# A change to a kernel

A Trainium2 kernel in raw Bass. Each change is traced through the code before it is run; then its result is given, and at the end why.

## The inputs

From the reference program:

~~~python
kernel_name = 'mk_conv_preact_d2_conv_nhwc512_r2_d96499'
~~~

The reference program's inputs, by name, type and shape:

~~~text
x: float32 [8, 48, 48, 256]
L0_conv_W_in: float32 [256, 1024]
L0_conv_conv_k: float32 [3, 3, 1, 512]
L0_conv_W_xproj: float32 [512, 40]
L0_conv_W_dt: float32 [8, 512]
L0_conv_b_dt: float32 [512]
L0_conv_A_log: float32 [16]
L0_conv_Dskip: float32 [512]
L0_conv_W_dtN: float32 [512, 16]
L0_conv_b_dtN: float32 [16]
L0_conv_ln_g: float32 [512]
L0_conv_ln_b: float32 [512]
L0_conv_W_out: float32 [512, 256]
L0_conv_b_out: float32 [256]
L1_conv_W: float32 [256, 256]
L1_conv_b: float32 [256]
~~~

## The kernel

This version passes the check below. Parts that the changes do not touch are left out, as marked.

~~~python
import itertools
from contextlib import ExitStack
import concourse.bass as bass
from concourse import mybir
F32 = mybir.dt.float32
BF16 = mybir.dt.bfloat16
ALU = mybir.AluOpType
ACT = mybir.ActivationFunctionType
B, H, W, C = 8, 48, 48, 256
D, NS, RANK = 512, 16, 8
GROUP = 8
P = 128
CH, DC = C // P, D // P
ROWS = 8
T = ROWS * W
K = H // ROWS
NT = T // P
HW = H * W
HALO = (ROWS + 2) * W
WP = W + 2
TAPS = 3
LN_EPS = GN_EPS = 1e-5
C_ROW = NS
DT_ROW = 2 * NS
XP_ROWS = DT_ROW + RANK
NWORK = 2
NHT = NT
PIECE = 4
NPIECE = NS // PIECE
BSLOTS = 3
NCOPY = 12
NCS = 1 + NS - NCOPY
PRE, PRE2, POST, L1, TIN, GN1 = "pre", "pre2", "post", "l1", "tin", "gn1"
L1_SLOTS = {1: ((0, 9),), 2: ((1, 1), (2, 9)), 3: ((3, 1), (4, 9)), 4: ((5, 1),)}
L1_AT = {kc: k for k, taken in L1_SLOTS.items() for kc, _ in taken}
TO_STEP = {1: 4, 9: 13}
TIN_CHUNKS = {2: (0, 1), 3: (2, 3), 4: (4, 5)}
TIN_STEPS = (6, 8)
Q = 32
NQ = P // Q
STEPS = NQ * 3
NBT = T * DC // 512
Y_LAG = 1
NTD = NT - 1
OWN = (8, 10, 11,)
NWT = NS - len(OWN)
CUT = 1024
FAR = 1e30
LEAST = 1e-28
STEP_GROUPS = {
# ... lines 51 to 68 left out
    for kc, a in L1_SLOTS.get(k, ()):
# ... lines 70 to 74 left out
        kc = TIN_CHUNKS[k][TIN_STEPS.index(s)]
# ... lines 76 to 98 left out
def following(b, k):
    return (b, k + 1) if k < K - 1 else (b + 1, 0)
# ... lines 101 to 114 left out
TURNS = bank_turns()
def turn(b, k, name):
    back = 0
    while k < 0:
        k, back = k + K, back + 1
    if isinstance(b, int):
        return TURNS.get((b - back, k, name))
    known = {i: TURNS[i - back, k, name] for i in range(1, B - 1) if (i - back, k, name) in TURNS}
    bank, last = known[B - 2]
    growth = last - known[B - 3][1]
    assert all(known[i] == (bank, last - (B - 2 - i) * growth) for i in known)
    assert last - (B - 3) * growth >= 0
    return bank, b * growth + (last - (B - 2) * growth)
def vssm_lif_kernel(nc, x, w_in, conv_k, w_xproj, w_dt, b_dt, a_log, dskip, w_dtn, b_dtn, ln_g, ln_b,
                    w_out, b_out, w1, b1, out):
    ctx = ExitStack()
    with ctx:
        def sb(name, shape, dt=F32):
            return ctx.enter_context(nc.sbuf_tensor(name, shape, dt))
        def sem(name):
            return ctx.enter_context(nc.semaphore(name))
# ... lines 136 to 154 left out
        w1t = sb("w1t", [P, CH, C])
        w1s = sb("w1s", [P, CH, C])
        b1c = sb("b1c", [P, CH])
        b1s = sb("b1s", [P, CH])
        half_neg = sb("half_neg", [P, 4])
        far = sb("far", [P, DC])
        img = sb("img", [P, 2, CH, HW])
        volt = sb("volt", [P, CH, HW])
# ... lines 163 to 173 left out
        st = sb("st", [P, 3, DC, T])
        a0 = sb("a0", [P, DC, NS])
        carry = sb("carry", [P, DC, NS])
        cs = sb("cs", [P, DC, NS])
        y = sb("y", [P, 2, NT, D])
        zs = xb
        ob = sb("ob", [P, CH, T])
# ... lines 181 to 188 left out
        gn_mv = [sb(f"gn_mv{w}", [P, CH, 2]) for w in range(2)]
        gn_mu = [sb(f"gn_mu{w}", [P, CH]) for w in range(2)]
        gn_dm = [sb(f"gn_dm{w}", [P, CH]) for w in range(2)]
        gn_sq = [sb(f"gn_sq{w}", [P, CH]) for w in range(2)]
        gn_dv = [sb(f"gn_dv{w}", [P, CH]) for w in range(2)]
        gn_ve = [sb(f"gn_ve{w}", [P, CH]) for w in range(2)]
        gn_rs = [sb(f"gn_rs{w}", [P, CH]) for w in range(2)]
        gn_mr = [sb(f"gn_mr{w}", [P, CH]) for w in range(2)]
        gn_nb = [sb(f"gn_nb{w}", [P, CH]) for w in range(2)]
        decay = ctx.enter_context(nc.psum_tensor("decay", [P, DC, T], F32))
        ht = ctx.enter_context(nc.psum_tensor("ht", [P, NHT, 512], F32))
        work = ctx.enter_context(nc.psum_tensor("work", [P, NWORK, 512], F32))
        brow = nc.dram_tensor("brow", [NS, T], F32).ap()
# ... lines 202 to 208 left out
        emptied = [sem(f"work_bank{i}_emptied") for i in range(NWORK)]
# ... lines 210 to 212 left out
        s_gdv = [sem(f"gn{w}_by_dve") for w in range(2)]
# ... lines 214 to 224 left out
        s_u = sem("scan_input_ready")
        s_scan0 = sem("first_scan_parts_done")
        s_scan = sem("scans_done")
# ... lines 228 to 232 left out
        s_carry = sem("carry_saved")
        s_cs = sem("carry_decayed")
# ... lines 235 to 237 left out
        s_yn = sem("y_normed")
        s_yz = sem("y_gated")
        s_w1s = sem("w1_scaled")
        s_volt = sem("membrane_steps")
        s_spike = sem("spikes_added")
        s_out = sem("out_tile_stored")
        s_edge = sem("xn_edge_zeroed")
        s_hold = {e: sem(f"{e}_wait_held") for e in ("pool", "act", "dve", "sp", "pe")}
        block = ctx.enter_context(nc.Block())
        def need(eng, s, value):
            if not isinstance(value, int) or value > 0:
                eng.wait_ge(s, value)
        def hold(name, eng, b):
            if not isinstance(b, int):
                eng.sem_inc(s_hold[name], 1)
        def await_filled(eng, b, k, name):
            at = turn(b, k, name)
            if at is not None:
                eng.wait_ge(filled[at[0]], at[1] + 1)
                return at[0]
        def await_emptied(eng, b, k, name):
            at = turn(b, k, name)
            if at is not None:
                eng.wait_ge(emptied[at[0]], at[1] + 1)
        def claim(pe, b, k, name):
            i, before = turn(b, k, name)
            need(pe, emptied[i], before)
            return i
        def piece_slot(k, p):
            return (NPIECE * k + p) % BSLOTS
        def piece_turn(b, k, p):
            return b * (NPIECE * K // BSLOTS) + (NPIECE * k + p) // BSLOTS
        def flat(v):
            return v.rearrange("p c t -> p (c t)")
        def weighings(q, n):
            return q * NWT + sum(m not in OWN for m in range(n))
        def img_par(b, d=0):
            return (b + d + 2) % 2
        def walk(eng, iteration):
            for k in range(2, K):
                iteration(-1, k)
            for k in range(K):
                iteration(0, k)
            with eng.Fori(1, B - 1, 1) as b:
                for k in range(K):
                    iteration(b, k)
            for k in range(K):
                iteration(B - 1, k)
            for k in range(L1_AT[K - 1] + 1):
                iteration(B, k)
# ... lines 288 to 291 left out
            def load(dst, src):
                sp.dma_start(dst, src, allow_slow_non_contiguous=True).then_inc(s_w, 16)
            def load_x(b, kc, d):
                before = {0: 4 - K, 1: 2, 2: 2, 3: 3, 4: 3, 5: 4}[kc]
                await_filled(sp, b, before, f"ti{(kc - 1) % K}_1")
                sp.dma_start(xin[:, :, :], x_v[b + d, kc].rearrange("(m p) c -> p m c", p=P)).then_inc(s_xin, 16)
# ... lines 298 to 316 left out
            def store(b, kc):
                await_emptied(sp, b, L1_AT[kc], f"to{kc}_1")
                sp.dma_start(out_v[b - 1, kc].rearrange("(m p) c -> p m c", p=P),
                             ot[:, :, :]).then_inc(s_out, 16)
            def copy_rows(b, k, c):
                await_emptied(sp, b, k, f"xh{c}")
                hold("sp", sp, b)
                await_filled(sp, b, k if c > 1 else k - 1, f"cv{(c - 2) % DC}")
                hold("sp", sp, b)
                for g in range(NQ):
                    for dy in range(TAPS):
                        sp.dma_start(tri[dy * Q:(dy + 1) * Q, c % 2, g, :, :],
                                     xhp[g * Q:(g + 1) * Q, c % 3, dy:dy + ROWS, :]).then_inc(s_tri[c], 16)
            def write_rows(b, k):
                q1 = b * K + k + 1
                await_emptied(sp, b, k, "dn")
                if "main" in does(b, k):
                    sp.wait_ge(s_bbc[piece_slot(k, NPIECE - 1)], 16 * (piece_turn(b, k, NPIECE - 1) + 1))
                hold("sp", sp, b)
                sp.dma_start(brow, xp[0:NS, :]).then_inc(s_brow, 16)
                sp.wait_ge(s_brow, 16 * (q1 + 1))
                hold("sp", sp, b)
            def load_piece(b, k, p):
                g = (b * K + k) * NPIECE + p
                need(sp, s_u, PIECE * (g + 1 - BSLOTS))
                hold("sp", sp, b)
                rows = brow[p * PIECE:(p + 1) * PIECE, :].rearrange("(o n) t -> o (n t)", o=1)
                i = piece_slot(k, p)
                sp.dma_start(bbc[:, i, :, :].rearrange("p n t -> p (n t)"),
                             rows.to_broadcast([P, PIECE * T])).then_inc(s_bbc[i], 16)
# ... lines 347 to 377 left out
        N_W = (1 + TAPS * TAPS + 4 + 1 + 6 + 1 + 2) * 16
        @block.gpsimd
        def _(pool):
# ... lines 381 to 383 left out
            g.memset(far[:, :], FAR)
            g.memset(xhp[:, :, :, :], 0.0)
            g.memset(volt[:, :, :], 0.0)
            g.memset(ident[:, :], 0.0)
            g.memset(group_mean[:, :], 1.0 / GROUP).then_inc(s_set_pool, 1)
            pool.wait_ge(s_set_pool, 1)
            g.affine_select(out=ident[:, :], in_=ident[:, :], compare_op=ALU.not_equal, fill=1.0, base=0,
# ... lines 391 to 408 left out
            def scale_input(w, e, b, k):
                await_emptied(pool, b, k, f"gv{w}")
                g.tensor_tensor(gn_rs[w][:, :], gn_ve[w][:, :], half_neg[:, 0:CH], ALU.pow).then_inc(s_gpl[w], 1)
                pool.wait_ge(s_gpl[w], e * 3 + 1)
                g.tensor_tensor(gn_mr[w][:, :], gn_mu[w][:, :], gn_rs[w][:, :], ALU.mult).then_inc(s_gpl[w], 1)
                pool.wait_ge(s_gpl[w], e * 3 + 2)
                hold("pool", pool, b)
                g.tensor_scalar(gn_nb[w][:, :], gn_mr[w][:, :], -1.0, 0.0, ALU.mult, ALU.add).then_inc(s_gpl[w], 1)
            def zero_edges(b, k):
                k1 = (k + 1) % K
                if k1 in (0, K - 1):
                    await_filled(pool, b, k - 1, f"z{DC - 1}")
                    hold("pool", pool, b)
                    edge = slice(0, W) if k1 == 0 else slice(HALO - W, HALO)
                    g.memset(xn[:, k1 % 3, :, edge], 0.0).then_inc(s_edge, 1)
            def scan_input(b, k, n, ahead):
                kq = (k + ahead) % K
                bq = b + (k + ahead) // K
                i = (b * K + k + ahead) * NS + n
                j = (kq * NS + n) % 3
                p = n // PIECE
                if n % PIECE == 0:
                    pool.wait_ge(s_bbc[piece_slot(kq, p)], 16 * (piece_turn(bq, kq, p) + 1))
                need(pool, s_ht, NT * (i - 2))
                if n == 0:
                    await_emptied(pool, b, k, f"cv{DC - 1}")
                kk, nn = (kq, n - 3) if n >= 3 else (kq - 1, n - 3 + NS)
                if 0 <= kk < K - 1:
                    saved(bq * (K - 1) + kk, nn)
                slot = st[:, j, :, :]
                u = g.tensor_tensor(slot, xc[:, kq % 2, :, :],
                                    bbc[:, piece_slot(kq, p), n % PIECE, :].unsqueeze(1).to_broadcast([P, DC, T]),
                                    ALU.mult)
                if kq > 0:
                    u.then_inc(s_ux, 1)
                    pool.wait_ge(s_ux, (bq * (K - 1) + kq - 1) * NS + n + 1)
                    pool.wait_ge(s_cs, (bq * (K - 1) + kq - 1) * NCS + 1 + max(0, n - NCOPY + 1))
                    g.tensor_tensor(st[:, j, :, 0], st[:, j, :, 0], cs[:, :, n], ALU.add).then_inc(s_u, 1)
                else:
                    u.then_inc(s_u, 1)
            def saved(e, n):
                if n < NCOPY:
                    pool.wait_ge(s_carry, e * NCOPY + n + 1)
                else:
                    pool.wait_ge(s_cs, e * NCS + 1 + n - NCOPY + 1)
            def save_carry(b, k, n):
                last = st[:, (k * NS + n) % 3, :, T - 1]
                pool.wait_ge(s_scan, (b * K + k) * NS + n + 1)
                if n < NCOPY:
                    hold("pool", pool, b)
                    g.tensor_copy(carry[:, :, n], last).then_inc(s_carry, 1)
                else:
                    g.tensor_tensor(cs[:, :, n], last, a0[:, :, n], ALU.mult).then_inc(s_cs, 1)
            def decay_carry(b, k):
                e = b * (K - 1) + k
                pool.wait_ge(s_a0, e + 1)
                pool.wait_ge(s_u, (b * K + k) * NS + NCOPY)
                pool.wait_ge(s_carry, (e + 1) * NCOPY)
                g.tensor_tensor(cs[:, :, 0:NCOPY], carry[:, :, 0:NCOPY], a0[:, :, 0:NCOPY], ALU.mult).then_inc(s_cs, 1)
            def accumulate_last(b, k, n, before):
                kq = (k - before) % K
                i = (b * K + k - before) * NS + n
                if n in OWN:
                    return
                if n == 0:
                    await_emptied(pool, b, k, "yi2")
                else:
                    pool.wait_ge(s_y2, i)
                pool.wait_ge(s_wt, weighings(b * K + k - before, n + 1))
                g.tensor_tensor(y[:, kq % 2, NTD, :], y[:, kq % 2, NTD, :], weighed[:, n % 2, :],
                                ALU.add).then_inc(s_y2, 1)
            def gate(b, k, c):
                p0 = (k - 1) % 2
                yg = y[:, p0, :, :].rearrange("p m d -> p (m d)").rearrange("p (c t) -> p c t", c=DC)
                await_emptied(pool, b, k, f"z{c}")
                await_emptied(pool, b, k, f"bt{((c + 1) * T - 1) // 512}")
                g.tensor_tensor(zs[:, c, :], zs[:, c, :], yg[:, c, :], ALU.mult).then_inc(s_yz, 1)
            def iteration(b, k):
                do = does(b, k)
                q0 = b * K + k - 1
                for s in range(NS):
                    if s == 12 and k == 4 and TIN in do:
                        scale_input(0, b + 1, b, k)
                    if "main" in do:
                        if s == NCOPY + 1 and k < K - 1:
                            decay_carry(b, k)
                        if s > 0 and k < K - 1:
                            save_carry(b, k, s - 1)
                        if s == 0 and k > 0:
                            save_carry(b, k - 1, NS - 1)
                    if s < NS - 1 and "main" in do:
                        scan_input(b, k, s + 1, 0)
                    if s == NS - 1 and PRE in do:
# ... lines 502 to 506 left out
                    if s == Y_LAG and POST in do:
                        pool.wait_ge(s_lnmv, (q0 + 1) * NT)
                        hold("pool", pool, b)
                        g.tensor_scalar(ln_ve[:, :], ln_mv[:, :, 1], LN_EPS, 1.0, ALU.add, ALU.mult).then_inc(s_lnp, 1)
                        pool.wait_ge(s_lnp, q0 * 4 + 1)
                        g.tensor_tensor(ln_rs[:, :], ln_ve[:, :], half_neg[:, 0:NT], ALU.pow).then_inc(s_lnp, 1)
# ... lines 513 to 517 left out
                    if s == 9 and PRE in do:
                        pool.wait_ge(s_ln, b * K + k + 2)
                        p1 = (k + 1) % 2
                        g.tensor_tensor(dt[:, p1, :, :], xb[:, :, :], dt[:, p1, :, :], ALU.add).then_inc(s_dt, 1)
                    if s == 11 and POST in do:
                        gate(b, k, 0)
# ... lines 524 to 529 left out
                    if s == 3 and k == 1 and GN1 in do:
                        await_filled(pool, b, 1 - K, "b1")
                        pool.wait_ge(s_setp, 1)
                        await_filled(pool, b, L1_AT[K - 1] - K, f"l{K - 1}_1")
                        scale_input(1, b - 1, b, k)
                        pool.wait_ge(s_gpl[1], (b - 1) * 3 + 3)
                        hold("pool", pool, b)
                        for h in range(CH):
                            last = g.tensor_scalar(w1s[:, h, :], w1t[:, h, :], gn_rs[1][:, h:h + 1], 0.0,
                                                   ALU.mult, ALU.add)
                        last.then_inc(s_w1s, 1)
            walk(pool, iteration)
        @block.scalar
        def _(act):
            a = nc.scalar
            TABLES = "natural_log_exp_and_others"
# ... lines 546 to 548 left out
            def iteration(b, k):
# ... lines 550 to 554 left out
                def bank_copy(name, dst, cols, rows=P, view=lambda v: v, func=ACT.Copy, **kw):
                    i = await_filled(act, b, k, name)
                    if name[:2] == "ti":
                        hold("act", act, b)
                    a.activation(dst, view(work[0:rows, i, 0:cols]), func, **kw).then_inc(emptied[i], 1)
                def next_decay(s):
                    n = (s + 1) % NS
                    if (main if s < NS - 1 else pre):
                        ahead = 1 if s == NS - 1 else 0
                        qn = b * K + k + ahead
                        i = qn * NS + n
                        if n == 0:
                            act.wait_ge(s_far, qn + 1)
                            if isinstance(b, int) and b == -1:
                                act.wait_ge(s_set_dve, 3)
                        for h, (lo, hi) in enumerate(((0, CUT), (CUT, DC * T))):
                            need(act, (s_scan0, s_scan)[h], i)
                            a.activation(flat(decay[:, :, :])[:, lo:hi], flat(dt[:, (k + ahead) % 2, :, :])[:, lo:hi],
                                         ACT.Exp, scale=neg_a[:, n:n + 1]).then_inc(s_dec[h], 1)
                def clear_first_column():
                    act.wait_ge(s_dt, q1 + 1)
                    await_filled(act, b, k, "dn")
                    if k < K - 1:
                        act.wait_ge(s_a0, b * (K - 1) + k + 1)
                    a.activation(dt[:, p1, :, 0], far[:, :], ACT.Copy).then_inc(s_far, 1)
                def weigh(n, before):
                    kq = (k - before) % K
                    i = (b * K + k - before) * NS + n
                    if n == 0:
                        await_emptied(act, b, k - 1, "ct")
                    if n in OWN:
                        return
                    need(act, s_y2, i - 1)
                    act.wait_ge(s_ht, NT * (i + 1))
                    a.activation(weighed[:, n % 2, :], ht[:, NTD, :], ACT.Copy,
                                 scale=ct[:, kq % 2, NTD * NS + n:NTD * NS + n + 1]).then_inc(s_wt, 1)
                def first_decay():
                    e = b * (K - 1) + k
                    act.wait_ge(s_dt, q1 + 1)
                    need(act, s_cs, e * NCS)
                    if isinstance(b, int) and b <= 0:
                        act.wait_ge(s_set_dve, 3)
                    for c in range(DC):
                        last = a.activation(a0[:, c, :], neg_a[:, :], ACT.Exp, scale=dt[:, p1, c, 0:1])
                    last.then_inc(s_a0, 1)
                def exp_and_log():
                    await_emptied(act, b, k, f"dt{DC - 1}")
                    a.activation(dt[:, p1, :, :], dt[:, p1, :, :], ACT.Exp, scale=-1.0).then_inc(s_exp, 1)
                    act.wait_ge(s_exp, q1 + 1)
                    a.activation(dt[:, p1, :, :], dt[:, p1, :, :], ACT.Ln, bias=1.0).then_inc(s_ln, 1)
                def evacuate(name, kind):
# ... lines 606 to 633 left out
                    elif name[:2] == "bt":
# ... lines 635 to 638 left out
                        for u0, u1 in zip(cuts, cuts[1:]):
                            c = u0 // T
                            last = a.activation(yg[:, u0:u1], work[:, i, u0 - lo:u1 - lo], ACT.Identity,
                                                bias=beta[:, c:c + 1], scale=gamma[:, c:c + 1])
                        last.then_inc(emptied[i], 1)
                    elif name[0] == "z":
                        c = int(name[1:])
# ... lines 646 to 653 left out
                    elif name[:2] == "ti":
                        kc, h = int(name[2]), int(name[4])
                        if not (isinstance(b, int) and b < 1):
                            act.wait_ge(s_spike, (b - 1) * K + kc + 1)
                        bank_copy(name, img[:, img_par(b, 1), h, kc * T:(kc + 1) * T], T)
                    elif name[:2] == "to":
                        kc, half = int(name[2]), int(name[4])
                        if half == 0:
                            act.wait_ge(s_out, ((b - 1) * K + kc) * 16 + 16)
                        dst = ot[:, 0:2, :] if half == 0 else ot[:, 2:3, :]
                        n = 2 if half == 0 else 1
                        bank_copy(name, dst, n * C, view=lambda v, n=n: v.rearrange("p (m c) -> p m c", m=n))
                def normalise_input():
                    bx, kx = following(*following(b, k))
                    act.wait_ge(s_gpl[0], bx * 3 + 3)
                    await_filled(act, b, k, f"z{DC - 1}")
                    hold("act", act, b)
                    lo = kx * T - W
                    r0, r1 = (W if kx == 0 else 0), (HALO - W if kx == K - 1 else HALO)
                    for h in range(CH):
                        last = a.activation(xn[:, kx % 3, h, r0:r1],
                                            img[:, img_par(b, 0 if k < K - 2 else 1), h, lo + r0:lo + r1],
                                            ACT.Identity, bias=gn_nb[0][:, h:h + 1], scale=gn_rs[0][:, h:h + 1])
                    last.then_inc(s_xn, 1)
                for s in range(NS):
# ... lines 679 to 700 left out
                    if s < Y_LAG and post:
                        weigh(NS - Y_LAG + s, 1)
                    next_decay(s)
                    for kind, name in late:
                        if kind in do:
                            evacuate(name, kind)
                    if s in (10, 11) and post:
# ... lines 708 to 710 left out
        def _(dve):
# ... lines 712 to 717 left out
            dve.wait_ge(s_setp, 1)
            v.tensor_copy(w1t[:, :, :].rearrange("p h n -> p (h n)"), ht[:, 0, :]).then_inc(s_set_dve, 1)
            dve.wait_ge(s_set_act, 1)
            dve.wait_ge(s_set_dve, 2)
            v.tensor_scalar(neg_a[:, :], neg_a[:, :], -1.0, -LEAST, ALU.mult, ALU.min).then_inc(s_set_dve, 1)
            def channel_means(w, e):
                dve.wait_ge(s_gst[w], (e + 1) * CH * K)
                hold("dve", dve, e)
                for h in range(CH):
                    v.bn_aggr(gn_mv[w][:, h, :], gn_st[w][:, h, :]).then_inc(s_gag[w], 1)
            def group_deviation(w, e, b, k):
                i = await_filled(dve, b, k, f"gm{w}")
                v.tensor_copy(gn_mu[w][:, :], work[:, i, 0:CH]).then_inc(emptied[i], 1)
                await_emptied(dve, b, k, f"gm{w}")
                v.tensor_tensor(gn_dm[w][:, :], gn_mv[w][:, :, 0], gn_mu[w][:, :], ALU.subtract).then_inc(s_gdv[w], 1)
                dve.wait_ge(s_gdv[w], e * 3 + 1)
                v.tensor_tensor(gn_sq[w][:, :], gn_dm[w][:, :], gn_dm[w][:, :], ALU.mult).then_inc(s_gdv[w], 1)
                dve.wait_ge(s_gdv[w], e * 3 + 2)
                v.tensor_tensor(gn_dv[w][:, :], gn_sq[w][:, :], gn_mv[w][:, :, 1], ALU.add).then_inc(s_gdv[w], 1)
            def group_variance(w, b, k):
                i = await_filled(dve, b, k, f"gv{w}")
                v.tensor_scalar(gn_ve[w][:, :], work[:, i, 0:CH], GN_EPS, None, ALU.add).then_inc(emptied[i], 1)
            def half_charge(b, k, kc, h):
                cols = slice(kc * T, (kc + 1) * T)
                if h == 0:
                    if kc == 0:
                        await_emptied(dve, b, 1, "b1")
                    await_filled(dve, b, L1_AT[kc - 1] if kc > 0 else L1_AT[K - 1] - K, f"to{(kc - 1) % K}_1")
                i = await_filled(dve, b, k, f"l{kc}_{h}")
                v.scalar_tensor_tensor(out=ob[:, h, :], in0=work[:, i, 0:T], scalar=b1s[:, h:h + 1],
                                       in1=volt[:, h, cols], op0=ALU.add, op1=ALU.subtract).then_inc(emptied[i], 1)
            def charge(b, k, kc):
                cols = slice(kc * T, (kc + 1) * T)
                for h in range(CH):
                    await_emptied(dve, b, k, f"l{kc}_{h}")
                v.scalar_tensor_tensor(out=volt[:, :, cols], in0=ob[:, :, :], scalar=0.5,
                                       in1=volt[:, :, cols], op0=ALU.mult, op1=ALU.add).then_inc(s_volt, 1)
            def fire(b, k, kc):
                il = (b - 1) * K + kc
                cols = slice(kc * T, (kc + 1) * T)
                dve.wait_ge(s_volt, il * 2 + 1)
                v.scalar_tensor_tensor(out=ob[:, :, :], in0=volt[:, :, cols], scalar=1.0,
                                       in1=img[:, img_par(b, -1), :, cols], op0=ALU.is_ge,
                                       op1=ALU.add).then_inc(s_spike, 1)
                v.scalar_tensor_tensor(out=volt[:, :, cols], in0=volt[:, :, cols], scalar=1.0,
                                       in1=volt[:, :, cols], op0=ALU.is_lt, op1=ALU.mult).then_inc(s_volt, 1)
            def accumulate(b, k, n, before, m):
                kq = (k - before) % K
                q = b * K + k - before
                i = q * NS + n
                dve.wait_ge(s_ht, 3 * i + m + 1)
                if n == 0:
                    if m == 0:
                        await_emptied(dve, b, k - 1, "ct")
                        hold("dve", dve, b)
                    await_emptied(dve, b, k - 1, f"yi{m}")
                else:
                    dve.wait_ge(s_y, NTD * (i - 1) + m + 1)
                v.scalar_tensor_tensor(out=y[:, kq % 2, m, :], in0=ht[:, m, :],
                                       scalar=ct[:, kq % 2, m * NS + n:m * NS + n + 1],
                                       in1=y[:, kq % 2, m, :], op0=ALU.mult, op1=ALU.add).then_inc(s_y, 1)
            def accumulate_last(b, k, n):
                i = (b * K + k) * NS + n
                dve.wait_ge(s_ht, NT * (i + 1))
                dve.wait_ge(s_y2, i)
                v.scalar_tensor_tensor(out=y[:, k % 2, NTD, :], in0=ht[:, NTD, :],
                                       scalar=ct[:, k % 2, NTD * NS + n:NTD * NS + n + 1],
                                       in1=y[:, k % 2, NTD, :], op0=ALU.mult, op1=ALU.add).then_inc(s_y2, 1)
            def scan(b, k, n, h):
                i = (b * K + k) * NS + n
                lo, hi = ((0, CUT), (CUT, DC * T))[h]
                state = flat(st[:, (k * NS + n) % 3, :, :])
                dve.wait_ge(s_dec[h], i + 1)
                if h == 0:
                    dve.wait_ge(s_u, i + 1)
                else:
                    dve.wait_ge(s_scan0, i + 1)
                v.tensor_tensor_scan(state[:, lo:hi], flat(decay[:, :, :])[:, lo:hi], state[:, lo:hi],
                                     0.0 if h == 0 else state[:, lo - 1:lo], ALU.mult,
                                     ALU.add).then_inc((s_scan0, s_scan)[h], 1)
            def iteration(b, k):
                do = does(b, k)
# ... lines 800 to 803 left out
                for s in range(NS):
                    for h in range(2):
                        if main:
                            scan(b, k, s, h)
                        if s >= Y_LAG and main:
                            accumulate(b, k, s - Y_LAG, 0, h)
                        if s < Y_LAG and post:
                            accumulate(b, k, NS - Y_LAG + s, 1, h)
# ... lines 812 to 828 left out
                    if s in (13, 15) and post:
                        h = (s - 13) // 2
                        jw = await_filled(dve, b, k, f"wo{h}")
                        xs = img[:, img_par(b, -1 if k == 0 else 0), h, (k - 1) % K * T:((k - 1) % K + 1) * T]
                        v.scalar_tensor_tensor(out=xs, in0=work[:, jw, 0:T], scalar=bo[:, h:h + 1],
                                               in1=xs, op0=ALU.add, op1=ALU.add).then_inc(emptied[jw], 1)
                    if s in (14, 15) and post:
                        h, kc = s - 14, (k - 1) % K
                        await_emptied(dve, b, k, f"wo{h}")
                        hold("dve", dve, b)
                        v.bn_stats(gn_st[1][:, h, kc * 6:kc * 6 + 6],
                                   img[:, img_par(b, -1 if k == 0 else 0), h, kc * T:(kc + 1) * T]).then_inc(s_gst[1], 1)
                    if L1 in do:
                        for kc, a in L1_SLOTS.get(k, ()):
                            if s in (a, a + 1):
                                half_charge(b, k, kc, s - a)
                            if s == a + 1:
                                charge(b, k, kc)
                            if s == a + 2:
                                fire(b, k, kc)
                    if TIN in do and k in TIN_CHUNKS and s - 1 in TIN_STEPS:
                        kc = TIN_CHUNKS[k][TIN_STEPS.index(s - 1)]
                        for h in range(CH):
                            await_emptied(dve, b, k, f"ti{kc}_{h}")
                            hold("dve", dve, b)
                            v.bn_stats(gn_st[0][:, h, kc * 6:kc * 6 + 6],
                                       img[:, img_par(b, 1), h, kc * T:(kc + 1) * T]).then_inc(s_gst[0], 1)
                    if k == 4 and TIN in do:
                        if s == 9:
# ... lines 858 to 862 left out
                    if k == 1 and GN1 in do:
# ... lines 864 to 868 left out
                            group_variance(1, b, k)
                        if s == 4:
                            jw = await_filled(dve, b, k, "b1")
                            v.tensor_tensor(b1s[:, :], work[:, jw, 0:CH], b1c[:, :], ALU.add).then_inc(emptied[jw], 1)
            walk(dve, iteration)
        @block.tensor
        def _(pe):
# ... lines 876 to 885 left out
            def conv(b, k, c, i):
                pe.wait_ge(s_tri[c], (b * K + k + 2) * STEPS * 16)
                hold("pe", pe, b)
                for dx in range(TAPS):
                    for g in range(NQ):
                        last = t.matmul(work[g * Q:(g + 1) * Q, i, 0:T].rearrange("p (r w) -> p r w", w=W),
                                        conv_w[:, c * NQ + g, dx, :], tri[:, c % 2, g, :, dx:dx + W],
                                        start=dx == 0, stop=dx == TAPS - 1)
                return last
            def iteration(b, k):
# ... lines 896 to 918 left out
                for s in range(NS):
                    early, dve, late = groups(k, s)
                    for kind, name in early + [("states", "")] + dve + late:
# ... lines 922 to 993 left out
                        elif name[0] == "l":
                            kc, h = int(name[1]), int(name[3])
                            pe.wait_ge(s_w1s, b)
                            for hi in range(CH):
                                last = t.matmul(work[:, i, 0:T], w1s[:, hi, h * P:(h + 1) * P],
                                                img[:, img_par(b, -1), hi, kc * T:(kc + 1) * T],
                                                start=hi == 0, stop=hi == CH - 1)
                        elif name[:2] == "to":
                            kc, half = int(name[2]), int(name[4])
                            pe.wait_ge(s_spike, (b - 1) * K + kc + 1)
                            for m in ((0, 1) if half == 0 else (2,)):
                                for h in range(CH):
                                    o = (m - 2 * half) * C + h * P
# ... lines 1007 to 1019 left out
                        elif name[:2] == "gv":
                            w = int(name[2])
                            e = b + 1 if w == 0 else b - 1
                            pe.wait_ge(s_gdv[w], e * 3 + 3)
                            last = t.matmul(work[:, i, 0:CH], group_mean[:, :], gn_dv[w][:, :], start=True, stop=True)
                        last.then_inc(filled[i], 1)
            walk(pe, iteration)
_INS = ['x', 'L0_conv_W_in', 'L0_conv_conv_k', 'L0_conv_W_xproj', 'L0_conv_W_dt', 'L0_conv_b_dt', 'L0_conv_A_log',
        'L0_conv_Dskip', 'L0_conv_W_dtN', 'L0_conv_b_dtN', 'L0_conv_ln_g', 'L0_conv_ln_b', 'L0_conv_W_out',
        'L0_conv_b_out', 'L1_conv_W', 'L1_conv_b']
_OUTS = [((B, H, W, C), 'float32')]
def kernel(**inputs):
# ... lines 1032 to 1037 left out
    for name in _INS:
        a = _np.ascontiguousarray(inputs[name])
        arrays[f"in_{name}_dram"] = a
        args.append(nc.dram_tensor(f"in_{name}_dram", a.shape, _mybir.dt.from_np(a.dtype), kind="ExternalInput").ap())
    for i, (shape, dtype) in enumerate(_OUTS):
        dt = _mybir.dt.from_np(_np.dtype(dtype))
        args.append(nc.dram_tensor(f"out_{i}_dram", shape, dt, kind="ExternalOutput").ap())
# ... lines 1045 to 1049 left out
~~~

## The check

Each version is built for the chip and then run in the instruction-level simulator with its race detector on. The run must end, and the outputs must be finite and agree with the reference within bounds. A version can fail by a data race, a semaphore race, a deadlock, NaN or inf, wrong values, a read of memory that it has not written, or a refusal by the build. The simulator fills memory that was never written with NaN and refuses most reads of bytes that still belong to an earlier tile.

## Change 1, to the kernel above

~~~diff
--- before.py
+++ after.py
@@ -29,7 +29,6 @@
 NPIECE = NS // PIECE
 BSLOTS = 3
 NCOPY = 12
-NCS = 1 + NS - NCOPY
 PRE, PRE2, POST, L1, TIN, GN1 = "pre", "pre2", "post", "l1", "tin", "gn1"
 L1_SLOTS = {1: ((0, 9),), 2: ((1, 1), (2, 9)), 3: ((3, 1), (4, 9)), 4: ((5, 1),)}
 L1_AT = {kc: k for k, taken in L1_SLOTS.items() for kc, _ in taken}
@@ -156,6 +155,8 @@
         w1s = sb("w1s", [P, CH, C])
         b1c = sb("b1c", [P, CH])
         b1s = sb("b1s", [P, CH])
+        b1cs = sb("b1cs", [P, CH])
+        units = sb("units", [P, 2])
         half_neg = sb("half_neg", [P, 4])
         far = sb("far", [P, DC])
         img = sb("img", [P, 2, CH, HW])
@@ -238,6 +239,8 @@
         s_yn = sem("y_normed")
         s_yz = sem("y_gated")
         s_w1s = sem("w1_scaled")
+        s_unit = sem("membrane_unit_doubled")
+        s_kept = sem("membrane_copied")
         s_volt = sem("membrane_steps")
         s_spike = sem("spikes_added")
         s_out = sem("out_tile_stored")
@@ -384,6 +387,8 @@
             g.memset(far[:, :], FAR)
             g.memset(xhp[:, :, :, :], 0.0)
             g.memset(volt[:, :, :], 0.0)
+            g.memset(units[:, 0:1], 0.5)
+            g.memset(units[:, 1:2], 1.0)
             g.memset(ident[:, :], 0.0)
             g.memset(group_mean[:, :], 1.0 / GROUP).then_inc(s_set_pool, 1)
             pool.wait_ge(s_set_pool, 1)
@@ -434,7 +439,7 @@
                     await_emptied(pool, b, k, f"cv{DC - 1}")
                 kk, nn = (kq, n - 3) if n >= 3 else (kq - 1, n - 3 + NS)
                 if 0 <= kk < K - 1:
-                    saved(bq * (K - 1) + kk, nn)
+                    pool.wait_ge(s_carry, (bq * (K - 1) + kk) * NS + nn + 1)
                 slot = st[:, j, :, :]
                 u = g.tensor_tensor(slot, xc[:, kq % 2, :, :],
                                     bbc[:, piece_slot(kq, p), n % PIECE, :].unsqueeze(1).to_broadcast([P, DC, T]),
@@ -442,29 +447,19 @@
                 if kq > 0:
                     u.then_inc(s_ux, 1)
                     pool.wait_ge(s_ux, (bq * (K - 1) + kq - 1) * NS + n + 1)
-                    pool.wait_ge(s_cs, (bq * (K - 1) + kq - 1) * NCS + 1 + max(0, n - NCOPY + 1))
+                    pool.wait_ge(s_cs, (bq * (K - 1) + kq - 1) * 2 + (1 if n < NCOPY else 2))
                     g.tensor_tensor(st[:, j, :, 0], st[:, j, :, 0], cs[:, :, n], ALU.add).then_inc(s_u, 1)
                 else:
                     u.then_inc(s_u, 1)
-            def saved(e, n):
-                if n < NCOPY:
-                    pool.wait_ge(s_carry, e * NCOPY + n + 1)
-                else:
-                    pool.wait_ge(s_cs, e * NCS + 1 + n - NCOPY + 1)
-            def save_carry(b, k, n):
-                last = st[:, (k * NS + n) % 3, :, T - 1]
-                pool.wait_ge(s_scan, (b * K + k) * NS + n + 1)
-                if n < NCOPY:
-                    hold("pool", pool, b)
-                    g.tensor_copy(carry[:, :, n], last).then_inc(s_carry, 1)
-                else:
-                    g.tensor_tensor(cs[:, :, n], last, a0[:, :, n], ALU.mult).then_inc(s_cs, 1)
-            def decay_carry(b, k):
-                e = b * (K - 1) + k
+            def decay_carry(b, k, e, lo, hi):
                 pool.wait_ge(s_a0, e + 1)
-                pool.wait_ge(s_u, (b * K + k) * NS + NCOPY)
-                pool.wait_ge(s_carry, (e + 1) * NCOPY)
-                g.tensor_tensor(cs[:, :, 0:NCOPY], carry[:, :, 0:NCOPY], a0[:, :, 0:NCOPY], ALU.mult).then_inc(s_cs, 1)
+                pool.wait_ge(s_carry, e * NS + hi)
+                if lo == 0:
+                    pool.wait_ge(s_u, (b * K + k) * NS + NCOPY)
+                elif k > 1:
+                    pool.wait_ge(s_u, (b * K + k) * NS)
+                hold("pool", pool, b)
+                g.tensor_tensor(cs[:, :, lo:hi], carry[:, :, lo:hi], a0[:, :, lo:hi], ALU.mult).then_inc(s_cs, 1)
             def accumulate_last(b, k, n, before):
                 kq = (k - before) % K
                 i = (b * K + k - before) * NS + n
@@ -491,11 +486,9 @@
                         scale_input(0, b + 1, b, k)
                     if "main" in do:
                         if s == NCOPY + 1 and k < K - 1:
-                            decay_carry(b, k)
-                        if s > 0 and k < K - 1:
-                            save_carry(b, k, s - 1)
-                        if s == 0 and k > 0:
-                            save_carry(b, k - 1, NS - 1)
+                            decay_carry(b, k, b * (K - 1) + k, 0, NCOPY)
+                        if s == 2 and k > 0:
+                            decay_carry(b, k, b * (K - 1) + k - 1, NCOPY, NS)
                     if s < NS - 1 and "main" in do:
                         scan_input(b, k, s + 1, 0)
                     if s == NS - 1 and PRE in do:
@@ -532,11 +525,14 @@
                         pool.wait_ge(s_setp, 1)
                         await_filled(pool, b, L1_AT[K - 1] - K, f"l{K - 1}_1")
                         scale_input(1, b - 1, b, k)
+                        g.tensor_scalar(units[:, :], units[:, :], 2.0, 1.0, ALU.mult, ALU.mult).then_inc(s_unit, 1)
+                        pool.wait_ge(s_unit, b)
                         pool.wait_ge(s_gpl[1], (b - 1) * 3 + 3)
                         hold("pool", pool, b)
+                        g.tensor_scalar(b1cs[:, :], b1c[:, :], units[:, 0:1], 1.0, ALU.mult, ALU.mult)
                         for h in range(CH):
-                            last = g.tensor_scalar(w1s[:, h, :], w1t[:, h, :], gn_rs[1][:, h:h + 1], 0.0,
-                                                   ALU.mult, ALU.add)
+                            last = g.tensor_scalar(w1s[:, h, :], w1t[:, h, :], gn_rs[1][:, h:h + 1], units[:, 0:1],
+                                                   ALU.mult, ALU.mult)
                         last.then_inc(s_w1s, 1)
             walk(pool, iteration)
         @block.scalar
@@ -577,6 +573,12 @@
                     if k < K - 1:
                         act.wait_ge(s_a0, b * (K - 1) + k + 1)
                     a.activation(dt[:, p1, :, 0], far[:, :], ACT.Copy).then_inc(s_far, 1)
+                def save_carry(n):
+                    e = b * (K - 1) + k
+                    act.wait_ge(s_scan, (b * K + k) * NS + n + 1)
+                    need(act, s_cs, (e - 1) * 2 + (1 if n < NCOPY else 2))
+                    hold("act", act, b)
+                    a.activation(carry[:, :, n], st[:, (k * NS + n) % 3, :, T - 1], ACT.Copy).then_inc(s_carry, 1)
                 def weigh(n, before):
                     kq = (k - before) % K
                     i = (b * K + k - before) * NS + n
@@ -591,7 +593,7 @@
                 def first_decay():
                     e = b * (K - 1) + k
                     act.wait_ge(s_dt, q1 + 1)
-                    need(act, s_cs, e * NCS)
+                    need(act, s_cs, e * 2)
                     if isinstance(b, int) and b <= 0:
                         act.wait_ge(s_set_dve, 3)
                     for c in range(DC):
@@ -654,7 +656,7 @@
                     elif name[:2] == "ti":
                         kc, h = int(name[2]), int(name[4])
                         if not (isinstance(b, int) and b < 1):
-                            act.wait_ge(s_spike, (b - 1) * K + kc + 1)
+                            act.wait_ge(s_spike, ((b - 1) * K + kc + 1) * CH)
                         bank_copy(name, img[:, img_par(b, 1), h, kc * T:(kc + 1) * T], T)
                     elif name[:2] == "to":
                         kc, half = int(name[2]), int(name[4])
@@ -663,6 +665,11 @@
                         dst = ot[:, 0:2, :] if half == 0 else ot[:, 2:3, :]
                         n = 2 if half == 0 else 1
                         bank_copy(name, dst, n * C, view=lambda v, n=n: v.rearrange("p (m c) -> p m c", m=n))
+                def copy_membrane(kc, h):
+                    act.wait_ge(s_spike, ((b - 1) * K + kc) * CH + h + 1)
+                    hold("act", act, b)
+                    i = turn(b, k, f"l{kc}_{h}")[0]
+                    a.activation(volt[:, h, kc * T:(kc + 1) * T], work[:, i, 0:T], ACT.Copy).then_inc(s_kept, 1)
                 def normalise_input():
                     bx, kx = following(*following(b, k))
                     act.wait_ge(s_gpl[0], bx * 3 + 3)
@@ -701,6 +708,11 @@
                     if s < Y_LAG and post:
                         weigh(NS - Y_LAG + s, 1)
                     next_decay(s)
+                    if main and k < K - 1:
+                        save_carry(s)
+                    for kc, a0_step in (L1_SLOTS.get(k, ()) if L1 in do else ()):
+                        if s in (a0_step, a0_step + 1):
+                            copy_membrane(kc, s - a0_step)
                     for kind, name in late:
                         if kind in do:
                             evacuate(name, kind)
@@ -727,40 +739,43 @@
                     v.bn_aggr(gn_mv[w][:, h, :], gn_st[w][:, h, :]).then_inc(s_gag[w], 1)
             def group_deviation(w, e, b, k):
                 i = await_filled(dve, b, k, f"gm{w}")
-                v.tensor_copy(gn_mu[w][:, :], work[:, i, 0:CH]).then_inc(emptied[i], 1)
-                await_emptied(dve, b, k, f"gm{w}")
-                v.tensor_tensor(gn_dm[w][:, :], gn_mv[w][:, :, 0], gn_mu[w][:, :], ALU.subtract).then_inc(s_gdv[w], 1)
-                dve.wait_ge(s_gdv[w], e * 3 + 1)
-                v.tensor_tensor(gn_sq[w][:, :], gn_dm[w][:, :], gn_dm[w][:, :], ALU.mult).then_inc(s_gdv[w], 1)
-                dve.wait_ge(s_gdv[w], e * 3 + 2)
-                v.tensor_tensor(gn_dv[w][:, :], gn_sq[w][:, :], gn_mv[w][:, :, 1], ALU.add).then_inc(s_gdv[w], 1)
+                mean, off, square = (work[:, i, j * CH:(j + 1) * CH] for j in range(3))
+                v.tensor_copy(gn_mu[w][:, :], mean)
+                v.tensor_tensor(gn_dm[w][:, :], gn_mv[w][:, :, 0], mean, ALU.subtract).then_inc(s_gdv[w], 1)
+                v.tensor_tensor(off, gn_mv[w][:, :, 0], mean, ALU.subtract).then_inc(s_gdv[w], 1)
+                dve.wait_ge(s_gdv[w], e * 4 + 2)
+                v.tensor_tensor(square, off, gn_dm[w][:, :], ALU.mult).then_inc(s_gdv[w], 1)
+                dve.wait_ge(s_gdv[w], e * 4 + 3)
+                v.tensor_tensor(gn_dv[w][:, :], square, gn_mv[w][:, :, 1], ALU.add).then_inc(s_gdv[w], 1)
+                dve.wait_ge(s_gdv[w], e * 4 + 4)
+                dve.sem_inc(emptied[i], 1)
             def group_variance(w, b, k):
                 i = await_filled(dve, b, k, f"gv{w}")
                 v.tensor_scalar(gn_ve[w][:, :], work[:, i, 0:CH], GN_EPS, None, ALU.add).then_inc(emptied[i], 1)
-            def half_charge(b, k, kc, h):
+            def charge_and_fire(b, k, kc, h):
+                il = ((b - 1) * K + kc) * CH + h
                 cols = slice(kc * T, (kc + 1) * T)
                 if h == 0:
                     if kc == 0:
                         await_emptied(dve, b, 1, "b1")
                     await_filled(dve, b, L1_AT[kc - 1] if kc > 0 else L1_AT[K - 1] - K, f"to{(kc - 1) % K}_1")
                 i = await_filled(dve, b, k, f"l{kc}_{h}")
-                v.scalar_tensor_tensor(out=ob[:, h, :], in0=work[:, i, 0:T], scalar=b1s[:, h:h + 1],
-                                       in1=volt[:, h, cols], op0=ALU.add, op1=ALU.subtract).then_inc(emptied[i], 1)
-            def charge(b, k, kc):
+                now = work[:, i, 0:T]
+                v.scalar_tensor_tensor(out=now, in0=now, scalar=b1s[:, h:h + 1], in1=volt[:, h, cols],
+                                       op0=ALU.add, op1=ALU.add).then_inc(s_volt, 1)
+                dve.wait_ge(s_volt, il + 1)
+                hold("dve", dve, b)
+                v.scalar_tensor_tensor(out=ob[:, h, :], in0=now, scalar=units[:, 1:2],
+                                       in1=img[:, img_par(b, -1), h, cols], op0=ALU.is_ge,
+                                       op1=ALU.add).then_inc(s_spike, 1)
+            def reset(b, k, kc, h):
                 cols = slice(kc * T, (kc + 1) * T)
-                for h in range(CH):
-                    await_emptied(dve, b, k, f"l{kc}_{h}")
-                v.scalar_tensor_tensor(out=volt[:, :, cols], in0=ob[:, :, :], scalar=0.5,
-                                       in1=volt[:, :, cols], op0=ALU.mult, op1=ALU.add).then_inc(s_volt, 1)
-            def fire(b, k, kc):
-                il = (b - 1) * K + kc
-                cols = slice(kc * T, (kc + 1) * T)
-                dve.wait_ge(s_volt, il * 2 + 1)
-                v.scalar_tensor_tensor(out=ob[:, :, :], in0=volt[:, :, cols], scalar=1.0,
-                                       in1=img[:, img_par(b, -1), :, cols], op0=ALU.is_ge,
-                                       op1=ALU.add).then_inc(s_spike, 1)
-                v.scalar_tensor_tensor(out=volt[:, :, cols], in0=volt[:, :, cols], scalar=1.0,
-                                       in1=volt[:, :, cols], op0=ALU.is_lt, op1=ALU.mult).then_inc(s_volt, 1)
+                dve.wait_ge(s_kept, ((b - 1) * K + kc) * CH + h + 1)
+                hold("dve", dve, b)
+                i = turn(b, k, f"l{kc}_{h}")[0]
+                now = work[:, i, 0:T]
+                v.scalar_tensor_tensor(out=volt[:, h, cols], in0=now, scalar=units[:, 1:2], in1=volt[:, h, cols],
+                                       op0=ALU.is_lt, op1=ALU.mult).then_inc(emptied[i], 1)
             def accumulate(b, k, n, before, m):
                 kq = (k - before) % K
                 q = b * K + k - before
@@ -805,6 +820,10 @@
                     for h in range(2):
                         if main:
                             scan(b, k, s, h)
+                        if h == 1 and L1 in do:
+                            for kc, a in L1_SLOTS.get(k, ()):
+                                if s in (a, a + 1):
+                                    charge_and_fire(b, k, kc, s - a)
                         if s >= Y_LAG and main:
                             accumulate(b, k, s - Y_LAG, 0, h)
                         if s < Y_LAG and post:
@@ -841,11 +860,7 @@
                     if L1 in do:
                         for kc, a in L1_SLOTS.get(k, ()):
                             if s in (a, a + 1):
-                                half_charge(b, k, kc, s - a)
-                            if s == a + 1:
-                                charge(b, k, kc)
-                            if s == a + 2:
-                                fire(b, k, kc)
+                                reset(b, k, kc, s - a)
                     if TIN in do and k in TIN_CHUNKS and s - 1 in TIN_STEPS:
                         kc = TIN_CHUNKS[k][TIN_STEPS.index(s - 1)]
                         for h in range(CH):
@@ -869,7 +884,9 @@
                             group_variance(1, b, k)
                         if s == 4:
                             jw = await_filled(dve, b, k, "b1")
-                            v.tensor_tensor(b1s[:, :], work[:, jw, 0:CH], b1c[:, :], ALU.add).then_inc(emptied[jw], 1)
+                            dve.wait_ge(s_w1s, b)
+                            v.scalar_tensor_tensor(out=b1s[:, :], in0=work[:, jw, 0:CH], scalar=units[:, 0:1],
+                                                   in1=b1cs[:, :], op0=ALU.mult, op1=ALU.add).then_inc(emptied[jw], 1)
             walk(dve, iteration)
         @block.tensor
         def _(pe):
@@ -1000,7 +1017,7 @@
                                                 start=hi == 0, stop=hi == CH - 1)
                         elif name[:2] == "to":
                             kc, half = int(name[2]), int(name[4])
-                            pe.wait_ge(s_spike, (b - 1) * K + kc + 1)
+                            pe.wait_ge(s_spike, ((b - 1) * K + kc + 1) * CH)
                             for m in ((0, 1) if half == 0 else (2,)):
                                 for h in range(CH):
                                     o = (m - 2 * half) * C + h * P
@@ -1020,7 +1037,7 @@
                         elif name[:2] == "gv":
                             w = int(name[2])
                             e = b + 1 if w == 0 else b - 1
-                            pe.wait_ge(s_gdv[w], e * 3 + 3)
+                            pe.wait_ge(s_gdv[w], e * 4 + 4)
                             last = t.matmul(work[:, i, 0:CH], group_mean[:, :], gn_dv[w][:, :], start=True, stop=True)
                         last.then_inc(filled[i], 1)
             walk(pe, iteration)
~~~

### Trace

1. The diff in order:
 - NCS goes. SBUF tiles b1cs [P,2] and units [P,2] and semaphores s_unit and s_kept arrive.
 - Pool sets units to 0.5 and 1.0.
 - scan_input waits on s_carry, and on s_cs at two per tile. save_carry leaves Pool for ACT. decay_carry runs as two ranges, 0:12 and 12:16.
 - GN1 doubles units, writes b1cs and scales w1s by units[:,0].
 - ACT gains save_carry and copy_membrane. first_decay and "ti" counts change.
 - group_deviation uses work columns 0:6 and four s_gdv steps.
 - half_charge, charge and fire become charge_and_fire, before accumulate m=1, plus reset.
 - b1s becomes a scaled sum. PE counts on s_spike and s_gdv change.

2. Space and legality. The tiles add 16 bytes per partition, and two semaphores are added. Each VectorE instruction has at most one PSUM tensor: `now` with volt or img, `mean` with gn_mv, `off` with gn_dm, `square` with gn_mv. The Trainium skill's PSUM page allows one PSUM input and 4-byte writes, and all of these are F32. Pool's new operands are all SBUF.

3. Arithmetic of the membrane. Write V_t = 2^t v_t. The old v + 0.5(x − v) becomes V_t = V_{t-1} + 2^(t-1) x_t with threshold 2^t. At b=1, units doubles from (0.5, 1) to (1, 2): factor 2^0, threshold 2. At b=4 it is (8, 16), and at b=8 (128, 256). Weights take units[:,0], and b1s = work·units[:,0] + b1c·units[:,0]. Reset multiplies the copied V by now < threshold. The scale is a power of two, so it is exact and only ordinary rounding differs.

4. Is units overwritten while DVE still reads it? Doubling at b follows scale_input(1,…), whose `await_emptied(pool, b, k, f"gv{w}")` is met by group_variance of iteration b. DVE issues that after the previous image's last reset, and the queue is strict FIFO by the skill. The b1s read waits `dve.wait_ge(s_w1s, b)`, raised by the last w1s write, which follows the doubling and the b1cs write on Pool. Those touch the same partitions with the same core split, and the doubling itself is waited on through s_unit ≥ b. Closed in both directions.

5. Carry counts. ACT saves 16 per tile with k<5, so s_carry for tile e ends at 16(e+1). For e=0 the low decay at k=0, s=13 wants 12, and the high one at k=1, s=2 wants 16. s_cs reaches 1, then 2. scan_input of kq=1 wants 1 for n<12 (first met at k=0, s=15, after s=13) and 2 for n≥12 (after s=2). At b=3, k=2, e=17: the low decay wants 17·16+12=284, s_cs becomes 35 and later 36. The last e is 39, giving 640 and 80. The counts agree.

6. WAR on carry, cs and a0. ACT rewrites carry columns after s_cs (e−1)·2+1 or +2, so that range has been read. The low range of cs waits for s_u through n=11. The high range for k>1 waits for all of tile k−1. For k=1 the previous readers are the prior image's last tile, covered by k=0's low decay wait on s_u ≥ b·96+12. first_decay waits s_cs e·2, so a0's old contents were read by both ranges. These close.

7. st slot reuse. Pool fills n at slot (kq·16+n)%3 after s_carry for n−3. ACT's save waits s_scan. For tiles with kk=5 no save exists and the s_ht wait remains. Pool at s=13 waits for saves up to n=11, which ACT issues after next_decay(11), and that already waits for scan 11. At s=2 Pool waits for the n=15 save of the previous tile, which needs nothing from that Pool step. No cycle appears in the printed lines.

8. group_deviation. For e=0: gn_dm raises 1, off raises 2, wait 2; square raises 3, wait 3; gn_dv raises 4, wait 4; then the bank is released by sem_inc. PE's gv waits e·4+4. The sem_inc is a sequencer instruction, and the skill warns that a trailing one is no completion signal. Here the preceding wait is on the engine-attached increment of the final instruction, and the earlier gn_mu copy completes ahead of it. The warning is answered by that wait.

9. PSUM sharing on an l bank. DVE charge raises s_volt to il+1, and fire waits for it and raises s_spike. ACT copies only after s_spike il+1, when DVE has finished both accesses to the bank. DVE's next access is reset, after s_kept il+1. emptied is raised only by reset, so PE cannot reclaim early. For b=1, kc=0: il=0,1; for b=8, kc=5: il=94,95, and "to" wants 96. "ti" uses the same doubled count. No bank conflict remains.

10. volt and ob. ACT's volt write follows charge's read through s_spike, and reset follows it through s_kept. The next image's charge follows reset through emptied, the PE claim and filled. ob[h=0] waits for the previous to…_1 fill, and h=1 follows on the same queue. The img overwrite by "ti" waits for both halves. Closed.

11. Can reset and copy lock? With L1 slots a=1 and 9, ACT at that step copies after next_decay and before the late evacuations. DVE's scans of that step precede charge_and_fire, so next_decay can proceed; reset then waits for ACT only. A late PE fill of the same bank waits for reset, and ACT reaches that late evacuation after the copy. This order is acyclic.

12. The moved wait on filled l stands before accumulate(s−1, m=1). PE issues states before the dve group. Would PE's states at step s need that accumulate to free ht[1]? If they carry n=s, the move closes a cycle; if they carry n=s−1, it needs only accumulate(s−2). Those lines (transposes, PE iteration) are left out, so no cycle is established.

13. DVE at k=1, s=4 also waits for s_w1s. Pool needs gv and l5_1, both earlier, then no further input from DVE. This adds no cycle.

14. Weighing. Counts, scaling and bank hand-offs all close. The riskiest new access is ACT's read of the l bank that DVE wrote, closed by `act.wait_ge(s_spike, …)` with `dve.wait_ge(s_kept, …)`. The residual risk is a hang from step 12, resting on unseen lines. A pass is forecast.

Verdict before the run: it passes the check (chance of passing: 66 in 100).

### Result

The version passed the check. It also gave the right result on a Trainium2 chip.

## Why change 1 passed

A near version failed with a data race:

~~~text
PsumBankConflict: PSUM bank conflict (core 0): DVE READ(work) and the earlier Activation READ(work) both use PSUM bank 6, partitions 0-31, and nothing orders them: the earlier instruction is Activation instruction #818 and engine DVE is only synchronized with Activation instructions through #810.
Prior Instruction I-8012 : ACT Activation out=[dt.float32@volt_set:[[4608, 128], [1, 384]]] in=[dt.float32@work_set:[[1024, 128], [1, 384]], 0, 1, 0] func=ActivationFunctionType.Copy  update:S[membrane_copied]++1
[cut]
~~~

From that version to this one (the hunks that bear on the fault; 4 others are left out):

~~~diff
--- before.py
+++ after.py
@@ -667,5 +667,5 @@
                         bank_copy(name, dst, n * C, view=lambda v, n=n: v.rearrange("p (m c) -> p m c", m=n))
                 def copy_membrane(kc, h):
-                    act.wait_ge(s_volt, ((b - 1) * K + kc) * CH + h + 1)
+                    act.wait_ge(s_spike, ((b - 1) * K + kc) * CH + h + 1)
                     hold("act", act, b)
                     i = turn(b, k, f"l{kc}_{h}")[0]
@@ -769,5 +769,10 @@
                                        in1=img[:, img_par(b, -1), h, cols], op0=ALU.is_ge,
                                        op1=ALU.add).then_inc(s_spike, 1)
-                dve.wait_ge(s_kept, il + 1)
+            def reset(b, k, kc, h):
+                cols = slice(kc * T, (kc + 1) * T)
+                dve.wait_ge(s_kept, ((b - 1) * K + kc) * CH + h + 1)
+                hold("dve", dve, b)
+                i = turn(b, k, f"l{kc}_{h}")[0]
+                now = work[:, i, 0:T]
                 v.scalar_tensor_tensor(out=volt[:, h, cols], in0=now, scalar=units[:, 1:2], in1=volt[:, h, cols],
                                        op0=ALU.is_lt, op1=ALU.mult).then_inc(emptied[i], 1)
~~~

The easiest place to break was the bank behind each `l{kc}_{h}` turn. DVE now charges in place there, fires from it, ACT copies it out, and DVE resets from it, so two engines read one bank in turn.

The order holds through a chain. Fire reads `now` and raises `s_spike`. `copy_membrane` waits `act.wait_ge(s_spike, ((b - 1) * K + kc) * CH + h + 1)`, so ACT reads only after DVE's fire has completed. `reset` waits on `s_kept` for the same count, so DVE reads again only after ACT's copy. Only reset raises `emptied[i]`, so PE cannot refill the bank sooner.

In the near version ACT waited on `s_volt`, which the charge raises. Fire also waits only on that charge, so DVE's fire and ACT's copy both read the bank with nothing between them. The message fits: the earlier instruction is an Activation read of `work` into volt that updates `membrane_copied`, against a DVE read. The DVE instruction is not printed; it is likely the fire.

The rule is the skill's PSUM page: two engines on one bank and quadrant collide, reads against reads included. The message applies the same rule. This version also gave the right result on the chip.

The trace in hindsight. The forecast was right. Step 9 decided it, following charge, fire, copy and reset through `s_spike`, `s_kept` and `emptied`, and step 14 named that access as the riskiest. Its counts hold: b=8, kc=5 gives il 94 and 95, and "to" wants 96. The carry counts in step 5 also hold: 284, then 35 and 36, and 640 and 80 at the end. Step 12 rested on left-out PE lines and left a possible hang open; the pass settles that no hang occurred. Step 11 assumed the position of ACT's late evacuations, which the printed `for kind, name in late:` confirms.

To carry over. When a change lets a second engine read a PSUM bank that another engine still reads, check that its wait is on the last access of the other engine, reads included, and that the first engine's next access waits for it in turn.
